# A change to a kernel

A Trainium2 kernel in raw Bass. Each change is traced through the code before it is run; then its result is given, and at the end why.

## The inputs

From the reference program:

~~~python
kernel_name = 'mk_conv_preact_d4_conv_nchw2048_r4_1588b6'
~~~

The reference program's inputs, by name, type and shape:

~~~text
x: float32 [4, 512, 16, 32]
L0_conv_gate_w: float32 [8, 512]
L0_conv_w1: float32 [8, 1024, 512]
L0_conv_w2: float32 [8, 512, 1024]
L0_conv_w3: float32 [8, 1024, 512]
L1_conv_w3: float32 [512, 1, 3]
L1_conv_w7: float32 [512, 1, 7]
L1_conv_w15: float32 [512, 1, 15]
L1_conv_w_mix: float32 [32, 96]
L2_conv_w3: float32 [512, 1, 3]
L2_conv_w7: float32 [512, 1, 7]
L2_conv_w15: float32 [512, 1, 15]
L2_conv_w_mix: float32 [32, 96]
L3_conv_w3: float32 [512, 1, 3]
L3_conv_w7: float32 [512, 1, 7]
L3_conv_w15: float32 [512, 1, 15]
L3_conv_w_mix: float32 [32, 96]
~~~

## The kernel

This version passes the check below. Parts that the changes do not touch are left out, as marked.

~~~python
import concourse.bass as bass
from concourse import mybir
from contextlib import ExitStack
from dataclasses import dataclass
P = 128
BATCH, SEQ, D, F, E = 4, 512, 512, 1024, 8
QUARTERS = SEQ // P
TILES = BATCH * QUARTERS
TOKENS = BATCH * SEQ
TOP_K = 2
KD = D // P
KF = F // P
# ... lines 13 to 15 left out
MAX_BLOCKS = (TOP_K * TOKENS + E * (P - 1)) // P
COLUMNS = MAX_BLOCKS + 3
PARTS_OF_WEIGHT = 2
LOW = -3.0e38
FREE = 1
LAYERS, HEADS, HD = 3, 16, 32
SCALES = (3, 7, 15)
GROUPS = D // HD
COLS = SEQ
SPAN = GROUP_LANES
SPANS = COLS // SPAN
GROUP_SIZE = GROUP * D
PAIR = 2
LEAD = 4
SCALE_AT = (0, (SCALES[0] + 8) * HD, (SCALES[0] + SCALES[1] + 16) * HD)
LAGS = (sum(SCALES) + 8 * len(SCALES)) * HD
CHUNKS_PER_LAYER = GROUPS * HD // P
CHUNKS = 2 * (E - 1)
FILTERS_FREE = 128
ROW_OF_FILTERS = CHUNKS * P // HD * 2 * LAGS + (QUARTERS - 1) * HD
def windows(s):
    return (SCALES[s] + 1) // QUARTERS + 1
def head_units(h):
    return [divmod(3 * h + m, GROUPS) for m in range(3)]
def head_shared(h):
    units = head_units(h)
    return next((m, m + 1) for m in range(2) if units[m][0] == units[m + 1][0] and units[m][1] % 2 == 0)
def head_parts(h):
    return [(s, j, windows(s) - 1) for s, j in head_units(h)]
def head_single(h):
    return next(m for m in range(3) if m not in head_shared(h))
def head_tile(h):
    return head_units(h)[head_shared(h)[0]][1] // 2
def head_runs(h):
    runs, taken = [], 0
    for s, j, n in head_parts(h):
        if runs and runs[-1][0] == s and runs[-1][4] == n:
            runs[-1][2] += 1
        else:
            runs.append([s, j, 1, taken, n])
        taken += n
    return runs
def head_windows(h):
    return sum(n for _, _, n in head_parts(h)) + 2
HEAD_ORDER = (11, 12, 6, 13, 14, 15, 10, 7, 8, 9, 0, 1, 2, 3, 4, 5)
# ... lines 61 to 66 left out
PIECES = [(j, pair) for pair in range(2) for j in range(1, 7)] + [(j, None) for j in (11, 12, 7, 8, 9, 10, 13, 14, 15, 0)]
HALVES = 6
def same_batches(pair, other):
    return pair is None or other is None or pair == other
PIECE_OF = {(j, pair): max(i for i, (group, part) in enumerate(PIECES) if group == j and same_batches(part, pair))
            for j in range(GROUPS) for pair in (0, 1, None)}
EARLY_AT = {PIECE_OF[11, None]: range(1), PIECE_OF[12, None]: range(1, 3), PIECE_OF[10, None]: range(3, EARLY)}
def last_use(l, i):
    j, pair = PIECES[i]
    return max(n for n, (layer, h, part) in enumerate(TASKS)
               if layer == l and same_batches(part, pair) and any(group == j for _, group in head_units(h)))
RING = 36
RING_PLACE = {11: 0, 12: 14, 6: 28, 13: 0, 14: 14, 15: 0, 10: 14, 7: 28, 8: 0, 9: 16, 0: 8, 1: 24, 2: 0, 3: 14, 4: 19, 5: 28}
HEAD_SEQUENCE = [(l, h) for l in range(LAYERS) for h in HEAD_ORDER]
RING_AFTER, RING_COUNT = [], []
for _i, (_l, _h) in enumerate(HEAD_SEQUENCE):
    _at = RING_PLACE[_h]
# ... lines 84 to 90 stand in the diff
SINGLE_SLOT = {h: i % SINGLES for i, h in enumerate(HEAD_ORDER)}
SHARES = ((1, 0), (2, 0), (1, 1), (2, 1), (4, None), (5, None), (7, None), (3, None), (6, None), (0, None))
SHARE_OF = {(t, pair): max(i for i, (tile, part) in enumerate(SHARES) if tile == t and same_batches(part, pair))
            for t in range(GROUPS // 2) for pair in (0, 1, None)}
def share_first(i):
    tile, pair = SHARES[i]
    return next(n for n, (h, part) in enumerate(LAYER_ORDER) if head_tile(h) == tile and same_batches(part, pair))
def single_free(n):
    _, h, pair = TASKS[n]
    return max((m + 1 for m, (_, head, part) in enumerate(TASKS[:n])
                if SINGLE_SLOT[head] == SINGLE_SLOT[h] and same_batches(part, pair)), default=None)
def slot_free(l, i):
    tile, pair = SHARES[i]
    first = l * LAYER_TASKS + share_first(i)
    return max((n + 1 for n, (_, h, part) in enumerate(TASKS[:first])
                if TILE_SLOT[head_tile(h)] == TILE_SLOT[tile] and same_batches(part, pair)), default=None)
BANKS = 5
# ... lines 108 to 112 left out
PARTS = len(REDUCTIONS)
# ... lines 114 to 118 left out
STAT_FIRST, STAT_VARIANCE, STAT_STEPS = 2, 4, 5
# ... lines 120 to 123 left out
def build(nc, x, gate_wT, w13T, w2T, taps, mixT, out):
# ... lines 125 to 127 left out
    filters = nc.dram_tensor("filters", [QUARTERS, HD, ROW_OF_FILTERS], f32).ap()
    with ExitStack() as ctx:
# ... lines 130 to 137 left out
        to_row = sb("to_row", [P, 1 + COLUMNS], i32)
        put = sb("put", [P, 1], i32)
        row_value = sb("row_value", [P, 1 + COLUMNS])
# ... lines 141 to 169 left out
def experts_part(nc, block, lasting_ctx, x, gate_wT, w13T, w2T, acc, taps, mixT, filters, lasting):
# ... lines 171 to 179 left out
    with ExitStack() as ctx:
# ... lines 181 to 189 left out
        rows = sb("rows", [P, TILES, D])
# ... lines 191 to 196 left out
        xT_lo = sb("xT_lo", [P, KD, P], f32r)
        block_row = sb("block_row", [P, D])
        silu = sb("silu", [P, F])
        hidden = sb("hidden", [P, F])
        from_row = sb("from_row", [P, COLUMNS], i32)
        fetch = sb("fetch", [P, 1], i32)
        gate_sb = sb("gate_sb", [P, KD, HD])
        logits_T = sb("logits_T", [P, SEQ])
        pick_expert = sb("pick_expert", [P, E])
        early_w2 = w2_raw[:, :, :].rearrange("p k n -> p (k n)")
        late_rows = rows[:, :, :].rearrange("p i n -> p (i n)")
        filter_sb = late_rows[:, 0:4 * LAGS].rearrange("p (i s n) -> p i s n", i=2, s=2)
        taps_sb = late_rows[:, 4 * LAGS:4 * LAGS + CHUNKS * sum(SCALES)].rearrange("p (c k) -> p c k", c=CHUNKS)
        mix_at = 4 * LAGS + CHUNKS * sum(SCALES)
        mix_sb = late_rows[:, mix_at:mix_at + CHUNKS * 3 * HD].rearrange("p (c s d) -> p c s d", c=CHUNKS, s=3)
        gate_xT = early_w2.rearrange("p (s k n) -> p s k n", s=2, k=KD)
        place = w2_hi[:, :, :].rearrange("p k n -> p (k n)").rearrange("p (j i s) -> p j i s", j=TOP_K, s=P)
        id_block = w2_lo[:, :, :].rearrange("p k n -> p (k n)")[:, 0:TOP_K * TILES * COLUMNS].rearrange(
            "p (j i c) -> p j i c", j=TOP_K, i=TILES)
        at_block = late_rows[:, 0:TOP_K * TILES * COLUMNS].rearrange("p (j i c) -> p j i c", j=TOP_K, i=TILES)
        weight_block = w2_lo[:, :, :].rearrange("p k n -> p (k n)")[:, TOP_K * TILES * COLUMNS:(1 + PARTS_OF_WEIGHT) * TOP_K * TILES * COLUMNS].rearrange(
            "p (j i v c) -> p j i v c", j=TOP_K, i=TILES, v=PARTS_OF_WEIGHT)
        weight_part = sb("weight_part", [P, PARTS_OF_WEIGHT, TOP_K, TILES], f32r)
        pad_row = y_row[:, :]
        row_id = sb("row_id", [P, COLUMNS])
        no_row = sb("no_row", [P, COLUMNS])
        bn = sb("bn", [P, BATCH, QUARTERS, 6])
        mv = sb("mv", [P, BATCH, 2])
        gmv = sb("gmv", [P, BATCH, 2])
        dev = sb("dev", [P, BATCH, 2])
        rstd = sb("rstd", [P, BATCH, 4])
        ids = sb("ids", [P, TILES])
        pad_id = sb("pad_id", [P, 1])
        rev = sb("rev", [P, E])
        thresholds = sb("thresholds", [P, TILES])
        eq, score, pick1, pick2, lg2, mask, slot = (
            hidden[:, n * P:(n + 1) * P].rearrange("p (i e) -> p i e", e=E) for n in range(7))
        both_picks, both_slots = (hidden[:, n * P:(n + 2) * P].rearrange("p (j i e) -> p j i e", j=TOP_K, e=E) for n in (2, 0))
        restart, totals, running = (
            silu[:, n * P:(n + 1) * P].rearrange("p (e i) -> p e i", i=TILES) for n in range(3))
# ... lines 237 to 240 left out
        slot_id = sb("slot_id", [P, TOP_K, TILES], i32)
        slot_low = sb("slot_low", [P, TOP_K, TILES])
        slot_base = sb("slot_base", [P, TOP_K, TILES])
        block_row_at = sb("block_row_at", [P, COLUMNS])
        pick_weight = sb("pick_weight", [P, TOP_K, TILES])
        pair_end_ok = lasting.pair_end_ok
        pair_over = sb("pair_over", [1, PAIR, TILES])
# ... lines 248 to 262 left out
        d_step = sem("d_step")
# ... lines 264 to 287 left out
        normal_out = sem("normal_out")
# ... lines 289 to 306 left out
        filter_zero = sem("filter_zero")
        product_ok = sem("product_ok")
        filter_hi_ok = sem("filter_hi_ok")
        filter_ok = sem("filter_ok")
        def by_group(q):
            return filters[q, :, q * HD:q * HD + CHUNKS * P // HD * 2 * LAGS].rearrange("r (a n) -> r a n", n=2 * LAGS)
# ... lines 313 to 315 left out
        def load_w2(eng, e, half):
            k = slice(half * KF // 2, (half + 1) * KF // 2)
            eng.dma_start(w2_raw[:, k], w2T[bass.ds(e, 1), :, k].rearrange("o p t n -> (o p) t n"))\
               .then_inc(w2_in[half], 16)
        def all_blocks(eng, new_expert, body, after_first):
            def one_expert(e, first):
# ... lines 322 to 325 left out
                last = last_block_of(eng, table, e)
                with eng.If(last > first):
                    with eng.Fori(first + 1, last + 1) as g:
# ... lines 329 to 333 left out
        def _(sp):
            for b in range(BATCH):
                sp.dma_start(rows[:, b * QUARTERS:(b + 1) * QUARTERS, 0:D], x_rows[b]).then_inc(x_in[b], 16)
            for k in range(KD):
                load_w13(sp, 0, k)
            for b in range(BATCH):
                sp.wait_ge(normed, b + 1)
                sp.dma_start(normal_rows[b], rows[:, b * QUARTERS:(b + 1) * QUARTERS, 0:D]).then_inc(normal_out, 16)
            sp.wait_ge(normal_out, 16 * BATCH)
            sp.wait_ge(logits, BATCH)
            sp.dma_start(taps_sb, taps).then_inc(taps_in, 16)
            sp.dma_start(mix_sb, mixT).then_inc(taps_in, 16)
            for half in range(2):
                load_w2(sp, 0, half)
            sp.wait_ge(xT_done, 1)
            with sp.Fori(1, E) as e:
                for k in range(KD):
                    sp.wait_ge(w13_ok, (e - 1) * KD + k + 1)
                    if k >= 2:
                        sp.wait_ge(w13_in[k - 2], 16 * (e + 1))
                    load_w13(sp, e, k)
                for half in range(2):
                    sp.wait_ge(w2_ok, (e - 1) * 2 + half + 1)
                    sp.wait_ge(w13_in[KD - 2 + half], 16 * (e + 1))
                    load_w2(sp, e, half)
                for i in range(2):
                    wait_apart(sp, filter_ok, e * 2 + (i - 1), sp_passed)
                    for q in range(QUARTERS):
                        sp.dma_start(by_group(q)[:, bass.ds(e * 8 + (4 * i - 8), P // HD)],
                                     filter_sb[:, i].rearrange("p s n -> p (s n)")).then_inc(filters_out, 16)
        @block.gpsimd
        def _(pool):
# ... lines 366 to 393 left out
            step(nc.gpsimd.iota(block_row_at[:, :], pattern=[[P, COLUMNS]], base=0, channel_multiplier=0,
# ... lines 395 to 397 left out
            step(nc.gpsimd.iota(thresholds[:, :], pattern=[[P, TILES]], base=0, channel_multiplier=0,
# ... lines 399 to 408 left out
            def fetch_rows(g):
                at = slice(g, g + 1) if isinstance(g, int) else bass.ds(g, 1)
                nc.gpsimd.tensor_copy(fetch[:, :], from_row[:, at]).then_inc(fetch_ok, 1)
# ... lines 412 to 445 left out
        def _(act):
# ... lines 447 to 451 left out
            def copy_gate_xT(b, chunks):
                if b >= 2 and 0 in chunks:
                    act.wait_ge(gate_done, b - 1)
                for k in chunks:
                    act.wait_ge(gxT_ps, KD * b + k + 1)
                    nc.scalar.activation(gate_xT[:, b % 2, k, :], gate_banks[k], ACT.Copy).then_inc(gxT_sb, 1)
            def copy_logits_T(b):
# ... lines 459 to 461 left out
                nc.scalar.activation(logits_T[:, :], xT_ps[:, :], ACT.Copy).then_inc(logits_T_ok, 1)
# ... lines 463 to 469 left out
            def split_w13(e, g0, chunks=range(KD)):
                for k in chunks:
                    act.wait_ge(w13_in[k], 16 * (e + 1))
                    if not isinstance(e, int):
                        act.wait_ge(up_done, g0 * KD + (k + 1 - KD))
                    nc.scalar.activation(w13_hi[:, k], w13_raw[:, k], ACT.Copy).then_inc(w13_hi_ok, 1)
            split_w13(0, 0, range(2))
            act.wait_ge(gap_ready, 1)
            nc.scalar.activation(best[:, 3, :], best[:, 2, :], ACT.Exp).then_inc(exped, 1)
            def split_w2(e, g0):
                if not isinstance(e, int):
                    act.wait_ge(down_done, g0 + FREE)
                for half in range(2):
                    act.wait_ge(w2_in[half], 16 * (e + 1))
                    k = slice(half * KF // 2, (half + 1) * KF // 2)
                    nc.scalar.activation(w2_hi[:, k], w2_raw[:, k], ACT.Copy).then_inc(w2_hi_ok, 1)
            def after_first(e, g0):
                split_w2(e, g0)
# ... lines 488 to 494 stand in the diff
            def hT_high(g):
                act.wait_ge(hT_done, g + 1)
                act.wait_ge(down_done, g + FREE)
                nc.scalar.activation(hT_hi[:, :, :], hT_ps[:, :, :], ACT.Copy).then_inc(hT_hi_ok, 1)
            def weigh_y(g):
                act.wait_ge(down_done, g + 1 + FREE)
                act.wait_ge(y_free, g + 1)
                nc.scalar.activation(y_row[:, :], y_ps[:, :], ACT.Copy,
                                     scale=row_value[:, bass.ds(g + 1, 1)]).then_inc(y_ok, 1)
            def body(e, g, first):
                if not isinstance(g, int):
                    with act.If(g > 1):
                        weigh_y(g - 2)
                    hT_high(g - 1)
                act.wait_ge(up_done, KD * (g + 1))
                if not isinstance(g, int):
                    act.wait_ge(hidden_ok, g)
                nc.scalar.activation(silu[:, :].rearrange("p (a n) -> p a n", a=2), gate_ps[:, :, :], ACT.Silu).then_inc(silu_ok, 1)
                xT_high(g + 1)
                if isinstance(g, int):
                    act.wait_ge(values_ok, 1)
# ... lines 516 to 522 stand in the diff
            all_blocks(act, split_w13, body, after_first)
            g = last_block_of(act, table, E - 1)
            weigh_y(g - 1)
            hT_high(g)
            weigh_y(g)
        @block.vector
        def _(dve):
            steps = [0]
            def step(ins):
                steps[0] += 1
                ins.then_inc(d_step, 1)
                dve.wait_ge(d_step, steps[0])
            def flush():
                dve.wait_ge(d_step, steps[0])
            def count(ins):
                steps[0] += 1
                ins.then_inc(d_step, 1)
            def lane_sums(b, quarters):
                dve.wait_ge(x_in[b], 16)
                for q in quarters:
                    count(nc.vector.bn_stats(bn[:, b, q, :], rows[:, b * QUARTERS + q, 0:D]))
# ... lines 544 to 590 left out
            for first_batch, end_batch in ((0, BATCH - 1), (BATCH - 1, BATCH)):
                dve.wait_ge(logits, end_batch)
                t = slice(first_batch * QUARTERS, end_batch * QUARTERS)
                lg = logits_bank(first_batch)[:, 0:TILES * E].rearrange("p (i e) -> p i e", e=E)
# ... lines 595 to 599 left out
            def weigh_picks():
# ... lines 601 to 606 left out
                count(nc.vector.tensor_tensor(weight_part[:, 1], pick_weight[:, :, :], weight_part[:, 0].bitcast(f32), ALU.subtract))
# ... lines 608 to 612 left out
            step(nc.vector.tensor_tensor(over[:, :, :], running[:, :, TILES - 1:TILES].to_broadcast([P, E, TILES]),
                                         thresholds[:, None, :].to_broadcast([P, E, TILES]), ALU.is_gt))
# ... lines 615 to 618 left out
            for b in range(PAIR):
                end = (b + 1) * QUARTERS
                count(nc.vector.tensor_scalar(pair_over[0:1, b, :], thresholds[0:1, :], running[0:1, E - 1, end - 1:end], None, ALU.is_lt))
            step(nc.vector.tensor_scalar(nblocks[:, 3, :], nblocks[:, 2, :], float(P), None, ALU.mult))
            step(nc.vector.tensor_tensor(running[:, :, :], running[:, :, :], nblocks[:, 3, :, None].to_broadcast([P, E, TILES]), ALU.add))
            step(nc.vector.tensor_tensor(slot[:, :, :], running[:, :, :].rearrange("p e i -> p i e"),
                                         hT_ps[:, 0, :].rearrange("p (i e) -> p i e", e=E), ALU.subtract))
            step(nc.vector.tensor_tensor(both_slots, slot[:, None, :, :].to_broadcast([P, TOP_K, TILES, E]), both_picks, ALU.mult))
# ... lines 627 to 631 left out
            wide = [P, TILES, COLUMNS]
            dve.wait_ge(normal_out, 16 * BATCH)
            for j in range(TOP_K):
                count(nc.vector.tensor_tensor(at_block[:, j], block_row_at[:, None, :].to_broadcast(wide),
                                              slot_base[:, j, :, None].to_broadcast(wide), ALU.is_equal))
                nc.vector.tensor_tensor(place[:, j], slot_row[:, None, :].to_broadcast([P, TILES, P]),
                                        slot_low[:, j, :, None].to_broadcast([P, TILES, P]), ALU.is_equal).then_inc(place_ok, 1)
                flush()
                nc.vector.tensor_tensor(id_block[:, j], at_block[:, j], ids[:, :, None].to_broadcast(wide),
                                        ALU.mult).then_inc(id_block_ok, 1)
            def expand_weights():
                flush()
                for j in range(TOP_K):
                    for v in range(PARTS_OF_WEIGHT):
                        nc.vector.tensor_tensor(weight_block[:, j, :, v, :], at_block[:, j],
                                                weight_part[:, v, j, :, None].bitcast(f32).to_broadcast(wide),
                                                ALU.mult).then_inc(weight_block_ok, 1)
            def take_ids():
                dve.wait_ge(ids_done, 1)
                step(nc.vector.tensor_copy(row_id[:, :], hT_ps[:, 1, 0:COLUMNS]))
                step(nc.vector.tensor_scalar(from_row[:, :], row_id[:, :], -1.0, 0.0, ALU.add, ALU.max))
                dve.sem_inc(route_ok, 1)
            def take_targets():
                step(nc.vector.tensor_scalar(no_row[:, :], row_id[:, :], 0.0, None, ALU.is_equal))
                step(nc.vector.tensor_scalar(no_row[:, :], no_row[:, :], pad_id[:, :], None, ALU.mult))
                count(nc.vector.scalar_tensor_tensor(to_row[:, 1:1 + COLUMNS], row_id[:, :], -1.0, no_row[:, :], ALU.add, ALU.add))
# ... lines 658 to 661 left out
            def take_weights():
                dve.wait_ge(values_done, 1)
                step(nc.vector.tensor_copy(row_value[:, 1:1 + COLUMNS], y_ps[:, 0:COLUMNS]))
                nc.vector.tensor_tensor(row_value[:, 1:1 + COLUMNS], row_value[:, 1:1 + COLUMNS],
                                        y_ps[:, COLUMNS:2 * COLUMNS], ALU.add).then_inc(values_ok, 1)
# ... lines 667 to 671 left out
            def split_w2(e, g0):
                for half in range(2):
                    dve.wait_ge(w2_hi_ok, 2 * e + (half + 1))
                    k = slice(half * KF // 2, (half + 1) * KF // 2)
                    nc.vector.tensor_tensor(w2_lo[:, k], w2_raw[:, k], w2_hi[:, k].bitcast(f32),
                                            ALU.subtract).then_inc(w2_ok, 1)
            def after_first(e, g0):
                if isinstance(e, int):
                    split_w2(e, g0)
                    dve.wait_ge(taps_in, 32)
                    dve.wait_ge(filter_zero, 2)
                    return
                dve.wait_ge(filters_out, e * 128 + (FILTERS_FREE - 128))
                for i in range(2):
                    c = bass.ds(e * 2 + (i - 2), 1)
                    tap = 0
# ... lines 688 to 694 stand in the diff
                    last.then_inc(product_ok, 1)
# ... lines 696 to 702 stand in the diff
                nc.vector.tensor_tensor(xT_lo[:, :, :].rearrange("p a n -> p (a n)"), xT_ps[:, :],
                                        xT_hi[:, :, :].rearrange("p a n -> p (a n)").bitcast(f32), ALU.subtract).then_inc(xT_ok, 1)
            def hT_low(g):
                dve.wait_ge(hT_hi_ok, g + 1)
                nc.vector.tensor_tensor(hT_lo[:, :, :], hT_ps[:, :, :], hT_hi[:, :, :].bitcast(f32),
                                        ALU.subtract).then_inc(hT_ok, 1)
            def body(e, g, first):
                if not isinstance(g, int):
                    hT_low(g - 1)
                dve.wait_ge(silu_ok, g + 1)
                if not isinstance(g, int):
                    dve.wait_ge(hT_done, g)
                nc.vector.tensor_tensor(hidden[:, :].rearrange("p (a n) -> p a n", a=2),
                                        silu[:, :].rearrange("p (a n) -> p a n", a=2), up_ps[:, :, :],
                                        ALU.mult).then_inc(hidden_ok, 1)
                xT_low(g + 1)
# ... lines 719 to 731 left out
        def _(pe):
# ... lines 733 to 744 left out
            def transpose_batch(b, chunks):
                pe.wait_ge(normed, b + 1)
                for k in chunks:
                    if b:
                        pe.wait_ge(gxT_sb, KD * (b - 1) + k + 1)
                    for q in range(QUARTERS):
                        last = nc.tensor.transpose(gate_banks[k][:, q * P:(q + 1) * P],
                                                   rows[:, b * QUARTERS + q, k * P:(k + 1) * P], ident[:, :])
                    last.then_inc(gxT_ps, 1)
            def gate_product(b, chunks):
                if b and 0 in chunks:
                    pe.wait_ge(logits_T_ok, b)
                for k in chunks:
                    pe.wait_ge(gxT_sb, KD * b + k + 1)
                    last = nc.tensor.matmul(xT_ps[k * HD:(k + 1) * HD, :], gate_sb[:, k, :], gate_xT[:, b % 2, k, :], start=True, stop=True)
                if KD - 1 in chunks:
                    last.then_inc(gate_done, 1)
            def transpose_logits(b):
                pe.wait_ge(logits_T_ok, b + 1)
                pe.wait_ge(pick_expert_ok, 1)
                for q in range(QUARTERS):
                    i = b * QUARTERS + q
                    last = nc.tensor.matmul(logits_bank(b)[:, i * E:(i + 1) * E], logits_T[:, q * P:(q + 1) * P], pick_expert[:, :], start=True, stop=True)
                last.then_inc(logits, 1)
# ... lines 769 to 788 left out
            def find_rows(j):
                pe.wait_ge(place_ok, j + 1)
                pe.wait_ge(id_block_ok, j + 1)
                for i in range(TILES):
                    last = nc.tensor.matmul(hT_ps[:, 1, 0:COLUMNS], place[:, j, i, :], id_block[:, j, i, :],
                                            start=(j == 0 and i == 0), stop=(j == TOP_K - 1 and i == TILES - 1))
                return last
            def find_weights(j):
                pe.wait_ge(weight_block_ok, PARTS_OF_WEIGHT * (j + 1))
                for i in range(TILES):
                    last = nc.tensor.matmul(y_ps[:, 0:PARTS_OF_WEIGHT * COLUMNS], place[:, j, i, :],
                                            weight_block[:, j, i].rearrange("p v c -> p (v c)"),
                                            start=(j == 0 and i == 0), stop=(j == TOP_K - 1 and i == TILES - 1))
                return last
            def next_rows(g):
                pe.wait_ge(row_in, 16 * (g + 1))
                for k in range(KD):
                    last = nc.tensor.transpose(xT_ps[:, k * P:(k + 1) * P], block_row[:, k * P:(k + 1) * P], ident[:, :])
                last.then_inc(xT_done, 1)
            def down(g, w2_count):
# ... lines 809 to 815 left out
                for k in range(KF):
                    last = nc.tensor.matmul(y_ps[:, :], hT_lo[:, k, :], w2_hi[:, k, :], start=False, stop=(k == KF - 1))
                last.then_inc(down_done, 1)
            def body(e, g, first):
                pe.wait_ge(xT_ok, g + 1)
                for k in range(KD):
                    pe.wait_ge(w13_ok, KD * e + (k + 1))
                    for a, b in ((xT_hi, w13_hi), (xT_hi, w13_lo), (xT_lo, w13_hi)):
                        for t, o in ((0, gate_ps), (1, up_ps)):
                            for n in range(2):
                                last = nc.tensor.matmul(o[:, n, :], a[:, k, :], b[:, k, t, n * 512:(n + 1) * 512],
                                                        start=(k == 0 and a is xT_hi and b is w13_hi),
                                                        stop=(k == KD - 1 and a is xT_lo))
                    last.then_inc(up_done, 1)
# ... lines 830 to 836 left out
                for k in range(KF):
                    last = nc.tensor.transpose(hT_ps[:, k, :], hidden[:, k * P:(k + 1) * P], ident[:, :])
                last.then_inc(hT_done, 1)
# ... lines 840 to 848 left out
def conv_part(nc, block, lasting_ctx, acc, out, filters, lasting):
# ... lines 850 to 855 left out
    begin = (QUARTERS - 1) * HD
    filter_rows = phase_rows[:, begin:begin + CHUNKS * P // HD * 2 * LAGS].rearrange("p (j n) -> p j n", n=LAGS)
    with ExitStack() as ctx:
# ... lines 859 to 864 left out
        split = sb("split", [P, GROUPS, 2, PAIR, LEAD + P, PAIR], f32r)
        stream = sb("stream", [P, GROUPS, COLS])
        rowed = sb("rowed", [P, BATCH, QUARTERS, D])
        ring = sb("ring", [P, RING * 2 * P], f32r)
        shared = sb("shared", [P, SLOTS, 2, PAIR, LEAD + P, PAIR], f32r)
        single = sb("single", [P, SINGLES, PAIR, LEAD + P, PAIR], f32r)
# ... lines 871 to 891 left out
        ring_in = [sem(f"ring_in{h}") for h in range(HEADS)]
        shared_ok = sem("shared_ok")
        single_ok = sem("single_ok")
# ... lines 895 to 904 left out
        low_ok = sem("low_ok")
# ... lines 906 to 926 left out
        def split_of(j, part, pair):
            if pair is None:
                return split[:, j, part, :, LEAD:LEAD + P, :].rearrange("p a n c -> p a c n")
            return split[:, j, part, pair, LEAD:LEAD + P, :].rearrange("p n c -> p c n")
# ... lines 931 to 936 left out
                return t.rearrange("p (a n c) -> p a c n", a=PAIR, n=P)
            return t.rearrange("p (n c) -> p c n", n=P)
        def moving(t, pair, back):
            if pair is None:
                return t[:, :, LEAD - back:LEAD - back + P, :].rearrange("p a n c -> p a (n c)")
            return t[:, pair, LEAD - back:LEAD - back + P, :].rearrange("p n c -> p (n c)")
        @block.sync
        def _(sp):
            def load_rows(b):
                sp.dma_start(rowed[:, b], acc_rows[b]).then_inc(rows_in[b], 16)
            def load_filters(i):
                l, h = HEAD_SEQUENCE[i]
                if RING_AFTER[i] is not None:
                    sp.wait_ge(head_done, RING_AFTER[i])
                for s, j0, n, taken, count in head_runs(h):
                    at, width = (RING_PLACE[h] + taken) * 2 * P, count * P
# ... lines 953 to 970 stand in the diff
            sp.wait_ge(lasting.w13_ok, KD * E)
            sp.wait_ge(lasting.pair_end_ok, 1)
            for b in range(PAIR):
                wait_apart(sp, lasting.added, sp.value_load(table[0:1, E + b:E + b + 1], min_val=16, max_val=16 * (MAX_BLOCKS + 1)), lasting.sp_passed)
                load_rows(b)
            last = last_block_of(sp, table, E - 1)
            wait_apart(sp, lasting.down_done, last + 1 + FREE, lasting.sp_passed)
            sp.wait_ge(rows_in[PAIR - 1], 16)
            load_filters(1)
            wait_apart(sp, lasting.added, 16 * (last + 2), lasting.sp_passed)
            load_rows(2)
            load_rows(3)
            for i in range(2, len(HEAD_SEQUENCE)):
                load_filters(i)
            stores = 0
            for tasks, first, end, bs in STORES:
                sp.wait_ge(placed, tasks)
                for b in bs:
                    sp.dma_start(out_rows[b, :, :, first * HD:end * HD], rowed[:, b, :, first * HD:end * HD]).then_inc(stored, 16)
                    stores += 1
            sp.wait_ge(stored, 16 * stores)
        @block.gpsimd
        def _(pool):
            def both_parts(t, pair):
                if pair is None:
                    return t[:, :, :, LEAD:LEAD + P, :].rearrange("p v a n c -> p v a (n c)")
                return t[:, :, pair, LEAD:LEAD + P, :].rearrange("p v n c -> p v (n c)")
            def share(l, i):
                tile, pair = SHARES[i]
                slot = TILE_SLOT[tile]
                piece = l * len(PIECES) + max(PIECE_OF[j, pair] for j in (2 * tile, 2 * tile + 1)) + 1
                pool.wait_ge(high_ok, piece)
# ... lines 1003 to 1009 stand in the diff
                l, h, pair = TASKS[n]
                at = SINGLE_SLOT[h]
                j = head_units(h)[head_single(h)][1]
                piece = l * len(PIECES) + PIECE_OF[j, pair] + 1
                pool.wait_ge(high_ok, piece)
                if single_free(n) is not None:
# ... lines 1016 to 1024 stand in the diff
                        tail(l * LAYER_TASKS)
                    for i in range(len(SHARES)):
                        if share_first(i) == n:
                            share(l, i)
                    if n:
                        tail(l * LAYER_TASKS + n)
        @block.scalar
        def _(act):
            def lane_roots(pair):
                act.wait_ge(lane_step, LANE_STEPS * pair + LANE_VARIANCE)
                nc.scalar.activation(lane_std[:, :], lane_var[:, :], ACT.Sqrt).then_inc(lane_root, 1)
            def take_stream(i):
                j, pair = PIECES[i]
                act.wait_ge(turned, i + 1)
                nc.scalar.activation(stream[:, j, columns(pair)], turn_ps[i % 2][:, columns(pair)], ACT.Copy).then_inc(streamed, 1)
            def high(l, i):
                j, pair = PIECES[i]
                n = l * len(PIECES) + i
# ... lines 1043 to 1045 left out
                nc.scalar.activation(split_of(j, 0, pair), by_batch(scaled[n % SCALED][:, columns(pair)], pair), ACT.Copy).then_inc(high_ok, 1)
# ... lines 1047 to 1055 left out
            def place(n):
# ... lines 1057 to 1059 left out
                for b in batches(pair):
                    last = nc.scalar.activation(rowed[:, b, :, h * HD:(h + 1) * HD],
                                                turn_ps[k % 2][:, b * P:(b + 1) * P].rearrange("p (q d) -> p q d", d=HD),
                                                ACT.Identity, bias=lane_group[:, b, 0:1])
                last.then_inc(placed, 1)
# ... lines 1065 to 1074 left out
            for i in range(HALVES, len(PIECES)):
                if i + 1 < len(PIECES):
                    take_stream(i + 1)
                high(0, i)
            for l in range(1, LAYERS):
# ... lines 1080 to 1092 left out
                for i in range(5, len(PIECES)):
                    high(l, i)
            for n in range((LAYERS - 1) * LAYER_TASKS, LAYERS * LAYER_TASKS):
                place(n)
        @block.vector
        def _(dve):
# ... lines 1099 to 1104 left out
            def lane_centre(b):
# ... lines 1106 to 1114 left out
                nc.vector.tensor_scalar(stream[:, :, b * P:(b + 1) * P].rearrange("p j (q d) -> p j q d", d=HD),
                                        rowed[:, b].rearrange("p q (j d) -> p j q d", d=HD),
# ... lines 1117 to 1127 left out
            def norm_first(i):
                j, pair = PIECES[i]
                dve.wait_ge(streamed, i + 1)
                if i >= SCALED:
                    dve.wait_ge(high_ok, i - SCALED + 1)
                    dve.wait_ge(low_ok, i - SCALED + 1)
                nc.vector.tensor_tensor(by_span(scaled[i % SCALED][:, columns(pair)]), by_span(stream[:, j, columns(pair)]),
                                        over_spans(rstd, pair), ALU.mult).then_inc(normed, 1)
            def norm(l, i):
                j, pair = PIECES[i]
                n = l * len(PIECES) + i
                x = by_span(stream[:, j, columns(pair)])
                t = by_span(scaled[n % SCALED][:, columns(pair)])
                dve.wait_ge(low_ok, n - SCALED + 1)
                dve.wait_ge(high_ok, n - SCALED + 1)
                nc.vector.tensor_tensor(t, x, over_spans(mean, pair), ALU.subtract).then_inc(centred, 1)
                dve.wait_ge(centred, n - len(PIECES) + 1)
                nc.vector.tensor_tensor(t, t, over_spans(rstd, pair), ALU.mult).then_inc(normed, 1)
            def low(l, i):
                j, pair = PIECES[i]
                n = l * len(PIECES) + i
# ... lines 1149 to 1151 left out
                nc.vector.tensor_tensor(split_of(j, 1, pair), by_batch(scaled[n % SCALED][:, columns(pair)], pair),
                                        split_of(j, 0, pair).bitcast(f32), ALU.subtract).then_inc(low_ok, 1)
            def add(n):
                l, h, pair = TASKS[n]
                dve.wait_ge(head_done, n + 1)
                if l == 0:
                    dve.wait_ge(streamed, PIECE_OF[h, pair] + 1)
# ... lines 1159 to 1173 left out
            def stats_begin(l, pair):
                at = STAT_FIRST + STAT_STEPS * (2 * (l - 1) + pair)
# ... lines 1176 to 1178 left out
                dve.wait_ge(stat_step, at + 1)
                nc.vector.tensor_tensor(msq[:, g], mean[:, g], mean[:, g], ALU.mult).then_inc(stat_step, 1)
                dve.wait_ge(stat_step, at + 2)
                nc.vector.tensor_tensor(var[:, g], stat_ps[:, 0, 1, g], msq[:, g], ALU.subtract).then_inc(stat_step, 1)
                dve.wait_ge(stat_step, at + 3)
                nc.vector.tensor_scalar(var[:, g], var[:, g], 0.0, EPS, ALU.max, ALU.add).then_inc(stat_step, 1)
            def stats_end(l, pair):
                at = STAT_FIRST + STAT_STEPS * (2 * (l - 1) + pair)
# ... lines 1187 to 1189 left out
                dve.wait_ge(stat_step, at + STAT_STEPS)
            lane_sums(0)
            nc.vector.memset(split[:, :, :, :, 0:LEAD, :].rearrange("p j v a n c -> p (j v a) (n c)").bitcast(f32), 0.0).then_inc(split_zeroed, 1)
            lane_centre(0)
            nc.vector.memset(shared[:, :, :, :, 0:LEAD, :].rearrange("p j v a n c -> p (j v a) (n c)").bitcast(f32), 0.0).then_inc(split_zeroed, 1)
            nc.vector.memset(single[:, :, :, 0:LEAD, :].rearrange("p j a n c -> p (j a) (n c)").bitcast(f32), 0.0).then_inc(split_zeroed, 1)
# ... lines 1196 to 1213 left out
            for i in range(HALVES, len(PIECES)):
                if i + 1 < len(PIECES):
# ... lines 1216 to 1220 left out
            for l in range(1, LAYERS):
                base = (l - 1) * LAYER_TASKS
                part = PARTS * (l - 1)
                for k in range(EARLY, TAIL):
                    add(base + k)
                    for r, (end, heads, pair) in enumerate(REDUCTIONS):
                        if end == k:
                            reduce(part + r, base + k, heads, pair)
                add(base + TAIL)
                add(base + TAIL + 1)
                reduce(part + 3, base + TAIL + 1, range(3, 5), 0)
                add(base + TAIL + 2)
                reduce(part + 4, base + TAIL + 2, range(5, 6), 0)
# ... lines 1234 to 1242 left out
                reduce(part + 5, base + TAIL + 4, range(3, 5), 1)
                low(l, 2)
                add(base + TAIL + 5)
                reduce(part + 6, base + TAIL + 5, range(5, 6), 1)
# ... lines 1247 to 1255 left out
                for i in range(6, len(PIECES)):
                    if i + 1 < len(PIECES):
# ... lines 1258 to 1266 left out
        def _(pe):
# ... lines 1268 to 1274 left out
            def spread_lanes(pair):
                pe.wait_ge(lane_step, LANE_STEPS * (pair + 1))
                for b in batches(pair):
                    at = slice(b * P // SPAN, (b + 1) * P // SPAN)
                    ins = nc.tensor.matmul(stat_ps[:, 0, 1, at], lane_rstd[:, b:b + 1].to_broadcast([P, P]), ident[:, 0:P:SPAN], start=True, stop=True)
                ins.then_inc(spread, 1)
            def turn(i):
                j, pair = PIECES[i]
# ... lines 1283 to 1285 left out
                for b in batches(pair):
                    last = nc.tensor.transpose(turn_ps[i % 2][:, b * P:(b + 1) * P], stream[:, j, b * P:(b + 1) * P], ident[:, :])
                last.then_inc(turned, 1)
            def unturn(n):
# ... lines 1290 to 1294 left out
                for b in batches(pair):
                    last = nc.tensor.transpose(turn_ps[k % 2][:, b * P:(b + 1) * P], stream[:, h, b * P:(b + 1) * P], ident[:, :])
                last.then_inc(unturned, 1)
            def total(l, part):
                end, heads, pair = REDUCTIONS[part]
                r = PARTS * (l - 1) + part
                pe.wait_ge(reduced, 2 * (r + 1))
                if part == PART_END[0]:
                    pe.wait_ge(stat_step, STAT_FIRST + STAT_STEPS * 2 * (l - 1) + STAT_VARIANCE - 1)
                if part == 0:
                    pe.wait_ge(stat_step, STAT_FIRST + STAT_STEPS * 2 * (l - 1))
                nc.tensor.matmul(stat_ps[:, 0, :, spans(pair)], whole[:, :], partial[r % 2][:, :, spans(pair)],
                                 start=(part == 0), stop=(part == PARTS - 1), skip_group_check=True).then_inc(totalled, 1)
            def head(n):
                l, h, pair = TASKS[n]
                i = HEAD_SEQUENCE.index((l, h))
                if n == 0:
                    pe.wait_ge(split_zeroed, 3)
                pe.wait_ge(ring_in[h], 16 * RING_COUNT[i])
                if n >= BANKS:
                    pe.wait_ge(summed, n - BANKS + 1)
                place = head_ps[n % BANKS][:, columns(pair)]
                if pair is None:
                    place = place.rearrange("p (a n) -> p a n", a=PAIR)
                at = RING_PLACE[h]
                for u, (s, j, count) in enumerate(head_parts(h)):
                    if u:
# ... lines 1322 to 1328 stand in the diff
                            pe.wait_ge(high_ok, piece)
                        nc.tensor.matmul(place, kernel_hi, x_hi, start=(u == 0 and a == 0), stop=False)
                        nc.tensor.matmul(place, kernel_lo, x_hi, start=False, stop=False)
                        if a == 0:
                            pe.wait_ge(low_ok, piece)
                        nc.tensor.matmul(place, kernel_hi, x_lo, start=False, stop=False)
# ... lines 1335 to 1341 stand in the diff
                nc.tensor.matmul(place, kernel_lo, x_hi, start=False, stop=False)
# ... lines 1343 to 1353 stand in the diff
                if l == 0 and k == 0 and u < 3:
                    turn(2 + u)
                    if u == 2:
                        turn(HALVES - 1)
                if l == 0 and k == 2 and u == 1:
                    lane_means(PAIR)
                    lane_means(PAIR + 1)
                if l == 0 and k == 2 and u == 2:
                    lane_deviations(1)
                if l == 0 and 3 <= k < 7 and u < 3:
                    for i in TURNS[k, u]:
                        turn(i)
                if l < LAYERS - 1:
                    for part, task, unit in ((0, 11, 1), (1, 15, 1), (2, 18, 2), (3, 19, 1), (4, 19, 3)):
                        if (k, u) == (task, unit):
                            total(l + 1, part)
                if l and k == 0 and u >= 2:
# ... lines 1371 to 1393 left out
def kernel(**inputs):
# ... lines 1395 to 1401 left out
    gate_wT = np.zeros((P, KD, HD), np.float32)
    gate_wT[:, :, 0:E] = a["L0_conv_gate_w"].T.reshape(KD, P, E).transpose(1, 0, 2)
    taps = np.zeros((P, CHUNKS, sum(SCALES)), np.float32)
    mixT = np.zeros((P, CHUNKS, len(SCALES), HD), np.float32)
    for l in range(LAYERS):
        mix = a[f"L{l + 1}_conv_w_mix"]
        for j in range(GROUPS):
            c, lanes = l * CHUNKS_PER_LAYER + j // 4, slice(j % 4, P, P // HD)
            for s, k in enumerate(SCALES):
                m = (GROUPS * s + j) % 3
                begin = sum(SCALES[:s])
                taps[lanes, c, begin:begin + k] = a[f"L{l + 1}_conv_w{k}"][j * HD:(j + 1) * HD, 0, ::-1]
                mixT[lanes, c, s, :] = mix[:, m * HD:(m + 1) * HD].T
# ... lines 1415 to 1421 left out
~~~

## The check

Each version is built for the chip and then run in the instruction-level simulator with its race detector on. The run must end, and the outputs must be finite and agree with the reference within bounds. A version can fail by a data race, a semaphore race, a deadlock, NaN or inf, wrong values, a read of memory that it has not written, or a refusal by the build. The simulator fills memory that was never written with NaN and refuses most reads of bytes that still belong to an earlier tile.

## Change 1, to the kernel above

~~~diff
--- before.py
+++ after.py
@@ -84,7 +84,7 @@
     _old = [(_layer, _head) for _layer, _head in HEAD_SEQUENCE[:_i]
             if RING_PLACE[_head] < _at + head_windows(_h) and _at < RING_PLACE[_head] + head_windows(_head)]
     RING_AFTER.append(max((_n + 1 for _n, (_layer, _head, _) in enumerate(TASKS) if (_layer, _head) in _old), default=None))
-    RING_COUNT.append((_l + 1) * (len(head_runs(_h)) + 5))
+    RING_COUNT.append((_l + 1) * (len(head_runs(_h)) + 3))
 TILE_SLOT = {1: 0, 3: 0, 2: 1, 4: 2, 0: 2, 5: 3, 7: 4, 6: 4}
 SLOTS = 5
 SINGLES = 3
@@ -488,7 +488,7 @@
                 if not isinstance(e, int):
                     for i in range(2):
                         act.wait_ge(product_ok, e * 2 + (i - 1))
-                        nc.scalar.activation(filter_sb[:, i, 0].bitcast(f32r), filter_sb[:, i, 1], ACT.Copy).then_inc(filter_hi_ok, 1)
+                        nc.scalar.activation(filter_sb[:, i, 1].bitcast(f32r), filter_sb[:, i, 0], ACT.Copy).then_inc(filter_hi_ok, 1)
             def xT_high(g):
                 act.wait_ge(xT_done, g + 1)
                 nc.scalar.activation(xT_hi[:, :, :].rearrange("p a n -> p (a n)"), xT_ps[:, :], ACT.Copy).then_inc(xT_hi_ok, 1)
@@ -516,7 +516,7 @@
             split_w13(0, 0, range(2, KD))
             act.wait_ge(normal_out, 16 * BATCH)
             for i in range(2):
-                nc.scalar.activation(filter_sb[:, i, 1].rearrange("p (a d) -> p a d", d=HD),
+                nc.scalar.activation(filter_sb[:, i, 0].rearrange("p (a d) -> p a d", d=HD),
                                      lasting.whole[:, None, 0:HD].to_broadcast([P, LAGS // HD, HD]), ACT.Copy, scale=0.0).then_inc(filter_zero, 1)
             act.wait_ge(table_ready, 1)
             xT_high(0)
@@ -688,7 +688,7 @@
                     for s, k in enumerate(SCALES):
                         at = SCALE_AT[s] + (QUARTERS - 1) * HD
                         last = nc.vector.tensor_tensor(
-                            filter_sb[:, i, 1, at:at + k * HD].rearrange("p (k d) -> p k d", d=HD),
+                            filter_sb[:, i, 0, at:at + k * HD].rearrange("p (k d) -> p k d", d=HD),
                             taps_sb[:, c, tap:tap + k].rearrange("p o k -> p (o k)")[:, :, None].to_broadcast([P, k, HD]),
                             mix_sb[:, c, s, :].to_broadcast([P, k, HD]), ALU.mult)
                         tap += k
@@ -696,7 +696,7 @@
                 split_w2(e, g0)
                 for i in range(2):
                     dve.wait_ge(filter_hi_ok, e * 2 + (i - 1))
-                    nc.vector.tensor_tensor(filter_sb[:, i, 1].bitcast(f32r), filter_sb[:, i, 1], filter_sb[:, i, 0],
+                    nc.vector.tensor_tensor(filter_sb[:, i, 0].bitcast(f32r), filter_sb[:, i, 0], filter_sb[:, i, 1],
                                             ALU.subtract).then_inc(filter_ok, 1)
             def xT_low(g):
                 dve.wait_ge(xT_hi_ok, g + 1)
@@ -953,18 +953,18 @@
                     sp.dma_start(ring[:, at:at + 2 * n * width].bitcast(f32).rearrange("p (a n) -> p a n", n=width),
                                  filter_rows[:, 2 * (l * GROUPS + j0):2 * (l * GROUPS + j0 + n), SCALE_AT[s]:SCALE_AT[s] + width]).then_inc(ring_in[h], 16)
                 at = (RING_PLACE[h] + head_windows(h) - 2) * 2 * P
-                for half, m in zip((1, 0), head_shared(h)):
-                    s, j, count = head_parts(h)[m]
-                    begin = SCALE_AT[s] + count * P
-                    sp.dma_start(ring[half * P // 2:(half + 1) * P // 2, at:at + 2 * P].bitcast(f32).rearrange("p (a n) -> p a n", n=P),
-                                 filter_rows[P // 2:P, 2 * (l * GROUPS + j):2 * (l * GROUPS + j + 1), begin:begin + P]).then_inc(ring_in[h], 16)
+                m = head_shared(h)[0]
+                s, j, count = head_parts(h)[m]
+                begin = SCALE_AT[s] + count * P
+                for part in range(2):
+                    sp.dma_start(ring[:, at + part * P:at + (part + 1) * P].bitcast(f32),
+                                 filter_rows[P // 2:P, 2 * (l * GROUPS + j) + part:2 * (l * GROUPS + j) + part + 3:2, begin:begin + P]
+                                 .rearrange("r u n -> u r n")).then_inc(ring_in[h], 16)
                 at += 2 * P
                 s, j, count = head_parts(h)[head_single(h)]
                 begin = SCALE_AT[s] + count * P
-                sp.dma_start(ring[:, at + P:at + 2 * P].bitcast(f32), filter_rows[:, 2 * (l * GROUPS + j) + 1, begin:begin + P]).then_inc(ring_in[h], 16)
-                for half in range(2):
-                    sp.dma_start(ring[half * P // 2:(half + 1) * P // 2, at:at + P].bitcast(f32),
-                                 filter_rows[P // 2:P, 2 * (l * GROUPS + j), begin:begin + P]).then_inc(ring_in[h], 16)
+                sp.dma_start(ring[:, at:at + P].bitcast(f32),
+                             filter_rows[P // 2:P, 2 * (l * GROUPS + j):2 * (l * GROUPS + j + 1), begin:begin + P].rearrange("r s n -> s r n")).then_inc(ring_in[h], 16)
             sp.wait_ge(filters_out, FILTERS_FREE + 16 * QUARTERS * CHUNKS)
             sp.wait_ge(lasting.w2_ok, 2 * E)
             load_filters(0)
@@ -1003,7 +1003,7 @@
                 pool.wait_ge(low_ok, piece)
                 if slot_free(l, i) is not None:
                     pool.wait_ge(head_done, slot_free(l, i))
-                for half, j in ((1, 2 * tile), (0, 2 * tile + 1)):
+                for half, j in ((0, 2 * tile), (1, 2 * tile + 1)):
                     nc.gpsimd.tensor_copy(both_parts(shared[half * P // 2:(half + 1) * P // 2, slot], pair),
                                           both_parts(split[P // 2:P, j], pair).bitcast(f32)).then_inc(shared_ok, 1)
             def tail(n):
@@ -1016,9 +1016,8 @@
                     pool.wait_ge(head_done, single_free(n))
                 nc.gpsimd.tensor_copy(moving(single[P // 2:P, at], pair, 0),
                                       moving(split[P // 2:P, j, 0], pair, 0).bitcast(f32)).then_inc(single_ok, 1)
-                pool.wait_ge(low_ok, piece)
                 nc.gpsimd.tensor_copy(moving(single[0:P // 2, at], pair, 0),
-                                      moving(split[P // 2:P, j, 1], pair, 0).bitcast(f32)).then_inc(single_ok, 1)
+                                      moving(split[P // 2:P, j, 0], pair, 0).bitcast(f32)).then_inc(single_ok, 1)
             for l in range(LAYERS):
                 for n in range(LAYER_TASKS):
                     if n == 0:
@@ -1322,7 +1321,7 @@
                         between(n, u)
                     piece = l * len(PIECES) + PIECE_OF[j, pair] + 1
                     for a in range(count):
-                        kernel_hi, kernel_lo = (ring[:, (2 * at + part * count + a) * P:(2 * at + part * count + a + 1) * P]
+                        kernel_lo, kernel_hi = (ring[:, (2 * at + part * count + a) * P:(2 * at + part * count + a + 1) * P]
                                                 for part in range(2))
                         x_hi, x_lo = (moving(split[:, j, part], pair, a) for part in range(2))
                         if a == 0:
@@ -1335,7 +1334,7 @@
                     at += count
                 between(n, 3)
                 a = head_parts(h)[head_shared(h)[0]][2]
-                kernel_hi, kernel_lo = (ring[:, (2 * at + part) * P:(2 * at + part + 1) * P] for part in range(2))
+                kernel_lo, kernel_hi = (ring[:, (2 * at + part) * P:(2 * at + part + 1) * P] for part in range(2))
                 x_hi, x_lo = (moving(shared[:, TILE_SLOT[head_tile(h)], part], pair, a) for part in range(2))
                 pe.wait_ge(shared_ok, 2 * (l * len(SHARES) + SHARE_OF[head_tile(h), pair] + 1))
                 nc.tensor.matmul(place, kernel_hi, x_hi, start=False, stop=False)
@@ -1343,11 +1342,12 @@
                 nc.tensor.matmul(place, kernel_hi, x_lo, start=False, stop=False)
                 at += 1
                 a = head_parts(h)[head_single(h)][2]
-                kernel_hi, kernel_lo = (ring[:, (2 * at + part) * P:(2 * at + part + 1) * P] for part in range(2))
-                x_both = moving(single[:, SINGLE_SLOT[h]], pair, a)
+                j = head_units(h)[head_single(h)][1]
+                kernel_both = ring[:, 2 * at * P:(2 * at + 1) * P]
+                pe.wait_ge(low_ok, l * len(PIECES) + PIECE_OF[j, pair] + 1)
+                nc.tensor.matmul(place, kernel_both[P // 2:P, :], moving(split[P // 2:P, j, 1], pair, a), start=False, stop=False)
                 pe.wait_ge(single_ok, 2 * (n + 1))
-                nc.tensor.matmul(place, kernel_hi, x_both, start=False, stop=False)
-                last = nc.tensor.matmul(place, kernel_lo, x_both, start=False, stop=True)
+                last = nc.tensor.matmul(place, kernel_both, moving(single[:, SINGLE_SLOT[h]], pair, a), start=False, stop=True)
                 last.then_inc(head_done, 1)
             def between(n, u):
                 l, k = divmod(n, LAYER_TASKS)
~~~

### Trace

1. The hunks, in the diff's order.
 - `RING_COUNT` adds 3 per head instead of 5.
 - ACT's `filter_hi_ok` copy now writes `filter_sb[:, i, 1]` from `filter_sb[:, i, 0]`.
 - ACT's start-up zeroing (`filter_zero`) moves from `filter_sb[:, i, 1]` to `filter_sb[:, i, 0]`.
 - The DVE products (`product_ok`) move to part 0.
 - The DVE subtraction (`filter_ok`) writes part 0 as part 0 minus part 1.
 - `load_filters`: the shared window takes two DMAs, one per part, and the single window takes one.
 - Pool `share`: half 0 holds the even group and half 1 the odd group.
 - Pool `tail`: the `low_ok` wait is gone, and the lower half of `single` copies split part 0.
 - PE: the kernel_lo/kernel_hi names are swapped in the loop and in the shared window.
 - PE: the single window becomes a 64-row matmul plus a 128-row matmul.

2. `RING_COUNT`. Per head, `load_filters` issues one DMA per run, two for the shared window and one for the single window, so runs + 3. Each adds 16 to `ring_in[h]`, and head h loads once per layer. The PE wait `16 * RING_COUNT[i]` at l=0 is 16·(runs+3), and at l=2 it is three times that. The counts agree.

3. Filter values. The product p is written in part 0. ACT rounds it into part 1 (hi). DVE then writes part 0 = p − hi (lo). `product_ok`, `filter_hi_ok` and `filter_ok` order this chain as before. Outside the taps part 0 starts at 0, hi becomes 0 and lo stays 0, so the next expert finds zeros there. DRAM therefore holds lo at row 2·group and hi at 2·group+1. The PE names `kernel_lo, kernel_hi` for part 0, 1 match.

4. Does the address of part 0 carry anything else at start-up? `filter_sb = late_rows[:, 0:4 * LAGS]` with "(i s n)". LAGS = (3+7+15+24)·32 = 49·32 = 1568 floats. Part (i=0, s=0) is therefore floats 0 to 1567, (0,1) is 1568 to 3135, (1,0) is 3136 to 4703 and (1,1) is 4704 to 6271. Another view has the same base: `at_block = late_rows[:, 0:TOP_K * TILES * COLUMNS]`. MAX_BLOCKS = (2·2048 + 8·127)//128 = 5112//128 = 39, COLUMNS = 42, TILES = 16, so `at_block` spans 2·16·42 = 1344 floats, 0 to 1343. The old zeroing at 1568 and 4704 missed it. The new zeroing for i=0 covers 0 to 1567 and contains all of `at_block` on all 128 partitions.

5. Are the two writers ordered? DVE side: `dve.wait_ge(normal_out, 16 * BATCH)`, then for j=0 `count(nc.vector.tensor_tensor(at_block[:, j], ...))` into floats 0 to 671, and for j=1 into 672 to 1343. `id_block` reads them after `flush()`. `expand_weights` reads `at_block[:, j]` again, four times in total, to make `weight_block`.
 ACT side: `split_w13(0, 0, range(2, KD))` waits only on `w13_in[2]` and `w13_in[3]`. Then comes `act.wait_ge(normal_out, 16 * BATCH)`, and the activation on `filter_sb[:, 0, 0]` follows. `act.wait_ge(table_ready, 1)` comes after the zeroing.
 `normal_out` reaching 64 releases both engines alike, and it orders neither against the other.

6. Could an earlier ACT wait put the zeroing after the last reader? The printed earlier waits are on `w13_in`, `gap_ready` and the gate chain (`gxT_ps`, and `gate_done` for b ≥ 2). All of those belong to stages before DVE builds `at_block`. `values_ok`, which does follow `expand_weights` through PE's `find_weights`, is waited for inside `body`, later in the ACT stream.
 In the other direction, DVE's `dve.wait_ge(filter_zero, 2)` sits in `after_first`, after routing, so it does not hold the `at_block` writes until after the zeroing. An ACT write and DVE writes and reads of the same bytes remain unordered. If the zeroing lands between DVE's write and the reads, ids or weights become zero. If it lands first, the values survive, but the accesses are still unordered. The Trainium skill's architecture overview states that engines run independently and are ordered only by semaphores.

7. Second zeroing, i=1: floats 3136 to 4703, clear of `at_block`. The normalised rows there have been stored by `normal_out`. The gate transposes on PE also read `rows`, and both the old zeroing and this one depend on ACT having drained the `gxT_ps` stage. That place closes without a new question.

8. Shared DMA: for part 0 the slice `2G+0 : 2G+3 : 2` picks rows 2G and 2G+2, which are lo of groups j and j+1. Part 1 picks the hi rows. `r u n -> u r n` gives 2·64 rows onto 128 partitions. Partitions 0–63 hold the even group, which is what the new `share` puts in half 0. The greatest row end, l=2 and j=14, is 2·46+4 = 96 of 112. The pairing holds.

9. Single window: ring partitions 0–63 hold lo and 64–127 hold hi, while `single` holds x_hi in both halves. The 128-row matmul gives lo·x_hi + hi·x_hi. The 64-row one gives hi·x_lo from `split[P // 2:P, j, 1]`. All three products are present. Both 64-row operands start at partition 64, a start that the Trainium skill's TensorE page allows. It precedes the matmul that increments `head_done`, and MATMULs complete in program order. The PE waits `low_ok` before it.

10. Removed Pool wait: the second copy now reads only part 0, and `high_ok` at the same piece covers that. The shared copies keep their own `low_ok` wait. No hole opens there.

11. Weighing: the conv side is consistent in counts, layout and products. The start-up zeroing moved onto `at_block`, with DVE writing and reading those 1344 floats while only `normal_out` precedes either side. That absence of order exists on every schedule, whereas damaged values depend on timing. The forecast is a data race between ACT's zeroing of `filter_sb[:, 0, 0]` and the DVE accesses of `at_block`, met during routing long before any output.

Verdict before the run: it fails with a data race (chance of passing: 4 in 100).

### Result

The version failed with a data race.

~~~text
RaceCondition: Single-core race (core 0)
WRITE(rows) without proper synchronization with prior op WRITE(rows) which is Activation instruction #31, but this WRITE is only synchronized with Activation instructions through #25.
Prior Instruction I-547 : ACT Activation wait:S[normal_out]>=64 out=[dt.float32@rows_set:[[8192, 128], [1, 1568]]] in=[dt.float32@whole_set:[[128, 128], [0, 49], [1, 32]], 0, 0, 0] func=ActivationFunctionType.Copy  update:S[filter_zero]++1
Current Instruction I-948 : DVE TensorTensor wait:S[normal_out]>=64 out=[dt.float32@rows_set:[[8192, 128], [1, 672]]] in=[dt.float32@block_row_at_set:[[42, 128], [0, 16], [1, 42]], dt.float32@slot_base_set:[[32, 128], [1, 16], [0, 42]]] op=AluOpType.is_equal  update:S[d_step]++1
~~~

## Trying a fix

Steps 4 to 6 found this fault. I-547 is the ACT zeroing of `filter_sb[:, 0, 0]`, 1568 floats of `rows`; I-948 is the DVE write of `at_block[:, 0]`, 672 floats at the same base. Both wait only for `normal_out` 64. Zeroing must follow `expand_weights`; `values_ok` gives that order.

~~~diff
--- before.py
+++ after.py
@@ -514,9 +514,9 @@
                 if isinstance(g, int):
                     act.wait_ge(values_ok, 1)
+                    for i in range(2):
+                        nc.scalar.activation(filter_sb[:, i, 0].rearrange("p (a d) -> p a d", d=HD),
+                                             lasting.whole[:, None, 0:HD].to_broadcast([P, LAGS // HD, HD]), ACT.Copy, scale=0.0).then_inc(filter_zero, 1)
             split_w13(0, 0, range(2, KD))
             act.wait_ge(normal_out, 16 * BATCH)
-            for i in range(2):
-                nc.scalar.activation(filter_sb[:, i, 0].rearrange("p (a d) -> p a d", d=HD),
-                                     lasting.whole[:, None, 0:HD].to_broadcast([P, LAGS // HD, HD]), ACT.Copy, scale=0.0).then_inc(filter_zero, 1)
             act.wait_ge(table_ready, 1)
             xT_high(0)
~~~

`values_ok` comes after all four `weight_block` products through PE, so both zeroings follow the last use of `at_block`. DVE still waits for `filter_zero` 2 before its filter products. The new risk is a cycle if the left-out block order puts `after_first` before the body, or another left-out user of these floats. The existing `values_ok` wait already needs the likely order, so neither weighs much; a hidden second fault on the convolution side weighs more. Chance of passing: 86 in 100.

The patched version passed the check.

The run confirms that zeroing after `values_ok` leaves no race and no cycle from the left-out block order, at which the forecast guessed; the patched version was not run on a chip. It cures the fault and keeps the change. It gives up overlap of the zeroing with routing; i=1, clear of `at_block`, need not wait. "Zeroing must follow `expand_weights`" holds only while the floats are shared: `at_block` could start at `LAGS` instead.

## Why change 1 failed

The deciding rule, engines ordered only by semaphores, is the Trainium skill's, from its architecture overview. Before the change, no order was needed: the zeroing covered part 1, clear of `at_block`.

A chip would be exposed too (not run). Zeroing between DVE's write and its reads loses routing data. Zeroing first leaves ones in part 0, and the products overwrite only the tap ranges 96 to 191, 448 to 671 and 928 to 1407, so the first filter chunk is wrong. Only zeroing after the last read is harmless.

The trace in hindsight. The forecast was right, and steps 4 and 5 decided it.
Step 3 is false where it says "Outside the taps part 0 starts at 0". For i=0 that fails when the zeroing lands before DVE's writes: ones from `is_equal` remain in gaps such as 192 to 447. Step 6 considers that order but notes only that "the values survive", not the spoiled filter.
Step 6 also rested on left-out lines for the stages behind ACT's earlier waits; the message settles it by naming the zeroing as the prior instruction and DVE's write of `at_block` as the current one, "only synchronized with Activation instructions through #25". The patched version settles, for the simulator's check, the doubts over counts, the pairing of shared halves, the single window and the removed Pool `low_ok` wait.

To carry over. When a change swaps which half of an aliased buffer is initialised, compute the range of every other view of that buffer and look for an order, by one semaphore or a chain of them, between the initialiser and that view's accesses on another engine. Check both orders: lost data in the view, and leftovers in regions that must stay zero.
